# A change to a kernel

A Trainium2 kernel in Tile. Each change is traced through the code before it is run; then its result is given, and at the end why.

## The inputs

From the reference program:

~~~python
kernel_name = 'mk_adj_resnorm_d2_adj_256_068f74'
~~~

The reference program's inputs, by name, type and shape:

~~~text
x: float32 [2708, 256]
adj: float32 [2708, 2708]
L0_gnn_W1: float32 [64, 256]
L0_gnn_W2: float32 [64, 64]
L0_gnn_W3: float32 [64, 256]
L0_gnn_U1: float32 [2, 256, 256]
L0_gnn_U2: float32 [2, 256, 256]
L0_gnn_ln_g: float32 [256]
L0_gnn_ln_b: float32 [256]
L1_gnn_W: float32 [4, 256, 64]
L1_gnn_a: float32 [4, 128, 1]
~~~

## The kernel

This version passes the check below. Parts that the changes do not touch are left out, as marked.

~~~python
from contextlib import ExitStack
import concourse.bass as bass
import concourse.tile as tile
from concourse import mybir
from concourse.masks import make_identity
from concourse._compat import with_exitstack
F32 = mybir.dt.float32
BF16 = mybir.dt.bfloat16
I32 = mybir.dt.int32
AF = mybir.ActivationFunctionType
ALU = mybir.AluOpType
AX = mybir.AxisListType
PSUM = bass.MemoryType.PSUM
P = 128
TOP_P = 0.9
LN_EPS = 1e-5
NEG_SLOPE = 0.2
CHUNK = 512
CHUNKS_0, SORTED_0 = 16, 56
CHUNKS_1, SORTED_1 = 28, 48
SEGS = 7
GUESS = (-15.51493, 1.904322, -0.01908268)
STEP = (0.8376, 6.606, 0.9177, 3.68, 3.28)
JUMP = (0.665, 13.0, 0.2)
NARROW = 26.0
SPEND_FIRST, SPEND_0 = 4, (2, 2, 2, 2, 2, 1)
SPEND_BETWEEN, SPEND_1 = 6, (5, 5, 4, 5, 5, 4)
HELD = 8
LN2 = 0.6931471805599453
Z_LOW, Z_HIGH = 1e-25, 1e30
@with_exitstack
def kernel_body(
    ctx: ExitStack,
    tc: tile.TileContext,
    x: bass.AP,
    adj: bass.AP,
    adjT: bass.AP,
    w1T: bass.AP,
    w2T: bass.AP,
    w3T: bass.AP,
    u1T: bass.AP,
    u2T: bass.AP,
    ln_g: bass.AP,
    ln_b: bass.AP,
    gat_w: bass.AP,
    gat_a: bass.AP,
    out: bass.AP,
):
    nc = tc.nc
    N, D = x.shape
    DA = w1T.shape[1]
    STEPS = u1T.shape[0]
    H, _, FO = gat_w.shape
    DC = D // P
    NT = (N + P - 1) // P
    rows = [P] * 16 + [110] * 6
    assert sum(rows) == N and len(rows) == NT
    off = [sum(rows[:t]) for t in range(NT + 1)]
    chunks = [(c, min(CHUNK, N - c)) for c in range(0, N, CHUNK)]
    groups = []
    for t in range(NT):
        if groups and len(groups[-1]) < 4 and rows[groups[-1][0]] == rows[t]:
            groups[-1].append(t)
        else:
            groups.append([t])
    assert STEPS == 2 and DC == 2 and DA == 64 and H * FO == D
    const = ctx.enter_context(tc.tile_pool(name="const", bufs=1))
    small = ctx.enter_context(tc.tile_pool(name="small", bufs=4))
    def by_tile(dst, src, nt0=0, nt1=NT):
        t = nt0
        while t < nt1:
            u = t
            while u < nt1 and rows[u] == rows[t]:
                u += 1
            nc.sync.dma_start(
                dst[: rows[t], t - nt0 : u - nt0, :],
                src[off[t] : off[u]].rearrange("(t p) d -> p t d", p=rows[t]),
            )
            t = u
    xe = const.tile([P, NT, D + 1], F32, name="xe")
    nc.gpsimd.memset(xe[:, :, D : D + 1], 1.0)
    wx = const.tile([P, DC, D + 2 * H], F32, name="wx")
    ident = const.tile([P, P], F32, name="ident")
    make_identity(nc, ident)
    offdiag = const.tile([P, P], F32, name="offdiag")
    nc.vector.tensor_scalar(offdiag, ident, -1.0, 1.0, op0=ALU.mult, op1=ALU.add)
    minus_half = const.tile([P, 1], F32, name="minus_half")
    nc.gpsimd.memset(minus_half, -0.5)
    bad = const.tile([1, 1], I32, name="bad")
    def load_x():
        step = 4
        for t0 in range(0, NT, step):
            by_tile(xe[:, t0:, 0:D], x, t0, min(t0 + step, NT))
    def layernorm(dst, src, m):
        st = small.tile([P, 6], F32, name="ln_st")
        nc.vector.bn_stats(st[:m], src)
        mv = small.tile([P, 2], F32, name="ln_mv")
        nc.vector.bn_aggr(mv[:m], st[:m])
        ve = small.tile([P, 1], F32, name="ln_ve")
        nc.gpsimd.tensor_scalar(ve[:m], mv[:m, 1:2], LN_EPS, None, op0=ALU.add)
        rs = small.tile([P, 1], F32, name="ln_rs")
        nc.gpsimd.tensor_tensor(rs[:m], ve[:m], minus_half[:m], op=ALU.pow)
        nc.vector.tensor_scalar(
            dst, src, mv[:m, 0:1], rs[:m], op0=ALU.subtract, op1=ALU.mult
        )
    def weigh(acc, e, m, value, pool, ps, copies, between=None):
        def turned(n):
            grp = groups[n]
            tr = ps.tile([P, 4, P], F32, name="tr")
            for q, t in enumerate(grp):
                nc.tensor.transpose(
                    tr[: rows[t], q, :m], e[:m, off[t] : off[t + 1]], ident[:m, :m]
                )
            eT = pool.tile([P, 4, P], F32, name="eT")
            copy = copies[n % len(copies)]
            k = rows[grp[0]]
            copy(eT[:k, : len(grp), :m], tr[:k, : len(grp), :m])
            return eT
        ahead = turned(0)
        for n, grp in enumerate(groups):
            eT = ahead
            if n + 1 < len(groups):
                ahead = turned(n + 1)
            for q, t in enumerate(grp):
                nc.tensor.matmul(
                    acc, eT[: rows[t], q, :m], value(t),
                    start=(t == 0), stop=(t == NT - 1),
                )
            if between:
                between(n)
    def general_layer0():
        with ExitStack() as l0:
            rowp = l0.enter_context(tc.tile_pool(name="rowp", bufs=2))
            w0 = l0.enter_context(tc.tile_pool(name="w0", bufs=1))
            w1_sb = w0.tile([P, DC, DA], F32, name="w1_sb")
            w3_sb = w0.tile([P, DC, DA], F32, name="w3_sb")
            w2_sb = w0.tile([P, DA], F32, name="w2_sb")
            u_sb = w0.tile([P, STEPS, 2, DC, D], F32, name="u_sb")
            g_sb = w0.tile([P, D], F32, name="g_sb")
            b_sb = w0.tile([P, D], F32, name="b_sb")
            load_x()
            nc.scalar.dma_start(w1_sb, w1T.rearrange("(c p) e -> p c e", p=P))
            nc.scalar.dma_start(w3_sb, w3T.rearrange("(c p) e -> p c e", p=P))
            for s in range(STEPS):
                nc.scalar.dma_start(w2_sb[s * DA : (s + 1) * DA, :], w2T)
            for s in range(STEPS):
# ... lines 147 to 150 left out
            NB = 24
            halves = w0.tile([P, NB], F32, name="halves")
            for k in range(NB):
                nc.gpsimd.memset(halves[:, k : k + 1], 2.0 ** (-k))
            keep = l0.enter_context(tc.tile_pool(name="keep", bufs=1))
            ep = l0.enter_context(tc.tile_pool(name="ep", bufs=2))
            wk = l0.enter_context(tc.tile_pool(name="wk", bufs=1))
            tpp = l0.enter_context(tc.tile_pool(name="tpp", bufs=4))
            adjp = l0.enter_context(tc.tile_pool(name="adjp", bufs=2))
            ps_lg = l0.enter_context(tc.tile_pool(name="ps_lg", bufs=2, space=PSUM))
            ps_tr = l0.enter_context(tc.tile_pool(name="ps_tr", bufs=2, space=PSUM))
            ps_ac = l0.enter_context(tc.tile_pool(name="ps_ac", bufs=2, space=PSUM))
            ps_sm = l0.enter_context(tc.tile_pool(name="ps_sm", bufs=2, space=PSUM))
            qT = keep.tile([P, N], F32, name="qT")
            kT = keep.tile([P, N], F32, name="kT")
            xf1 = keep.tile([P, NT, D], F32, name="xf1")
            xa1 = keep.tile([P, NT, D], F32, name="xa1")
            rinv = keep.tile([P, NT], F32, name="rinv")
            def project(s, t, src):
                m = rows[t]
                lo, hi = s * DA, (s + 1) * DA
                tp = ps_sm.tile([P, DC, P], F32, name="sm")
                for c in range(DC):
                    nc.tensor.transpose(tp[:, c, :m], src[:m, c * P : (c + 1) * P], ident[:m, :m])
                xT = rowp.tile([P, DC, P], F32, name="xT")
                nc.scalar.copy(xT[:, :, :m], tp[:, :, :m])
                pj = ps_sm.tile([P, 3, P], F32, name="sm")
                for n, w in enumerate((w1_sb, w3_sb)):
                    for c in range(DC):
                        nc.tensor.matmul(
                            pj[lo:hi, n, :m], w[:, c, :], xT[:, c, :m],
                            start=(c == 0), stop=(c == DC - 1),
                        )
                h1 = rowp.tile([P, P], F32, name="h1")
                nc.scalar.copy(h1[lo:hi, :m], pj[lo:hi, 0, :m])
                nc.scalar.copy(kT[lo:hi, off[t] : off[t + 1]], pj[lo:hi, 1, :m])
                nc.tensor.matmul(
                    pj[lo:hi, 2, :m], w2_sb[lo:hi, :], h1[lo:hi, :m], start=True, stop=True
                )
                nc.scalar.copy(qT[lo:hi, off[t] : off[t + 1]], pj[lo:hi, 2, :m])
            def scores(s, t):
                m = rows[t]
                lo, hi = s * DA, (s + 1) * DA
                e = ep.tile([P, N], F32, name="e")
                for c0, w in chunks:
                    lg = ps_lg.tile([P, CHUNK], F32, name="lg")
                    nc.tensor.matmul(
                        lg[:m, :w], qT[lo:hi, off[t] : off[t + 1]], kT[lo:hi, c0 : c0 + w],
                        start=True, stop=True,
                    )
                    nc.scalar.copy(e[:m, c0 : c0 + w], lg[:m, :w])
                nmx = small.tile([P, 1], F32, name="nmx")
                nc.vector.tensor_reduce(nmx[:m], e[:m], axis=AX.X, op=ALU.max, negate=True)
                z = small.tile([P, 1], F32, name="z")
                nc.scalar.activation(e[:m], e[:m], AF.Exp, bias=nmx[:m], accum_out=z[:m])
                tau = small.tile([P, 1], F32, name="tau")
                nc.vector.tensor_scalar(tau[:m], z[:m], TOP_P, None, op0=ALU.mult)
                return e, tau
            def top_p(t, e, tau):
                m = rows[t]
                cand = small.tile([P, 1], F32, name="cand")
                mass = small.tile([P, 1], F32, name="mass")
                hit = small.tile([P, 1], F32, name="hit")
                nc.vector.memset(cand, 2.0 ** (-15 + 8))
                def evaluate():
                    scr = wk.tile([P, N], F32, name="scr")
                    nc.vector.scalar_tensor_tensor(
                        scr[:m], e[:m], cand[:m], e[:m],
                        op0=ALU.is_ge, op1=ALU.mult, accum_out=mass[:m],
                    )
                jumps = [8, 4, 2, 1]
                for k, j in enumerate(jumps):
                    evaluate()
                    nxt = jumps[k + 1] if k + 1 < len(jumps) else 0
                    up, down = 2.0 ** nxt, 2.0 ** (nxt - j)
                    nc.vector.tensor_scalar(
# ... lines 227 to 231 left out
                bits = small.tile([P, NB], F32, name="bits")
                nc.vector.tensor_scalar(bits[:m], halves[:m], cand[:m], None, op0=ALU.mult)
                nc.vector.tensor_add(cand[:m], cand[:m], bits[:m, 1:2])
                for k in range(1, NB):
# ... lines 236 to 250 left out
                same = wk.tile([P, N], BF16, name="same")
                n_same = small.tile([P, 1], F32, name="n_same")
                nc.vector.tensor_scalar(
                    same[:m], e[:m], theta[:m], None,
                    op0=ALU.is_equal, op1=ALU.add, accum_out=n_same[:m],
                )
                ntheta = small.tile([P, 1], F32, name="ntheta")
                nc.vector.tensor_scalar(ntheta[:m], theta[:m], -1.0, None, op0=ALU.mult)
                rth = small.tile([P, 1], F32, name="rth")
                nc.vector.reciprocal(rth[:m], theta[:m])
                above = small.tile([P, 1], F32, name="above")
# ... lines 262 to 264 left out
                need = small.tile([P, 1], F32, name="need")
# ... lines 266 to 268 left out
                count = wk.tile([P, N], F32, name="scr")
# ... lines 270 to 279 left out
                rden = small.tile([P, 1], F32, name="rden")
                nc.vector.reciprocal(rden[:m], mass[:m])
                return rden
            def attend(t, e, rden, cur, dst):
                m = rows[t]
                ac = ps_ac.tile([P, CHUNK], F32, name="ac")
                weigh(ac[:m, :D], e, m, lambda j: cur[: rows[j], j, 0:D],
                      tpp, ps_tr, [nc.scalar.copy])
                nc.scalar.activation(dst, ac[:m, :D], AF.Copy, scale=rden[:m])
            def walk(s, t, dst):
                m = rows[t]
                blk = adjp.tile([P, NT, P], F32, name="blk")
                by_tile(blk[:, :, :m], adjT[:, off[t] : off[t + 1]])
                cur, w = (xe, D + 1) if s == 0 else (xf1, D)
                ac = ps_ac.tile([P, CHUNK], F32, name="ac")
                for j in range(NT):
                    nc.tensor.matmul(
                        ac[:m, :w], blk[: rows[j], j, :m], cur[: rows[j], j, 0:w],
                        start=(j == 0), stop=(j == NT - 1),
                    )
                r = rinv[:m, t : t + 1]
                if s == 0:
                    rsum = small.tile([P, 1], F32, name="rsum")
                    nc.vector.tensor_scalar(rsum[:m], ac[:m, D : D + 1], 1.0, None, op0=ALU.add)
                    nc.vector.reciprocal(r, rsum[:m])
                own = rowp.tile([P, D], F32, name="own")
                nc.vector.tensor_add(own[:m], ac[:m, :D], cur[:m, t, 0:D])
                nc.vector.tensor_scalar(dst, own[:m], r, None, op0=ALU.mult)
            def finish(t, xf2, xa2):
                m = rows[t]
                terms = (xf1[:m, t, :], xa1[:m, t, :], xf2[:m], xa2[:m])
                yT = rowp.tile([P, STEPS * 2 * DC, P], F32, name="yT")
                for n in range(STEPS):
                    tp = ps_sm.tile([P, 2 * DC, P], F32, name="sm")
                    for k in range(2):
                        for c in range(DC):
                            nc.tensor.transpose(
                                tp[:, k * DC + c, :m],
                                terms[2 * n + k][:, c * P : (c + 1) * P], ident[:m, :m],
                            )
                    nc.scalar.copy(yT[:, 2 * DC * n : 2 * DC * (n + 1), :m], tp[:, :, :m])
                zp = ps_ac.tile([P, CHUNK], F32, name="ac")
                us = u_sb.rearrange("p s k c e -> p (s k c) e")
                for n in range(STEPS * 2 * DC):
                    nc.tensor.matmul(
                        zp[:m, :D], yT[:, n, :m], us[:, n, :],
                        start=(n == 0), stop=(n == STEPS * 2 * DC - 1),
                    )
                xt = xe[:m, t, 0:D]
                hh = rowp.tile([P, D], F32, name="hh")
                nc.vector.tensor_add(hh[:m], zp[:m, :D], xt)
# ... lines 331 to 335 left out
            for t in range(NT):
                project(0, t, xe[:, t, 0:D])
            for s in range(STEPS):
                cur = xe if s == 0 else xa1
                ahead = scores(s, 0)
                for t in range(NT):
# ... lines 342 to 347 left out
                    else:
                        xf = rowp.tile([P, D], F32, name="xf2")
                        xa = rowp.tile([P, D], F32, name="xa2")
# ... lines 351 to 353 left out
                    if s == 0:
                        project(1, t, xa)
                    else:
                        finish(t, xf, xa)
    def fast_layer0():
        l0 = ExitStack()
        w0 = l0.enter_context(tc.tile_pool(name="w0", bufs=1))
        rowp = l0.enter_context(tc.tile_pool(name="rowp", bufs=2))
        keep = l0.enter_context(tc.tile_pool(name="keep", bufs=1))
        HN = N // 2
        HT = NT // 2
# ... lines 365 to 368 left out
        u_sb = w0.tile([P, 2, DC, STEPS, D], F32, name="u_sb")
        wq = w0.tile([P, DC, 2, DA], F32, name="wq")
        wk_sb = w0.tile([P, DC, 2, DA], F32, name="wk_sb")
        g_sb = w0.tile([P, D], F32, name="g_sb")
        b_sb = w0.tile([P, D], F32, name="b_sb")
# ... lines 374 to 381 left out
        def constant(name, value, width=1):
            c = w0.tile([P, width], F32, name=name)
            nc.gpsimd.memset(c, value)
            return c
# ... lines 386 to 390 left out
        place = w0.tile([P, 8], F32, name="place")
# ... lines 392 to 400 left out
        wants = w0.tile([P, NT, SEGS], F32, name="wants")
        haves = w0.tile([P, NT, SEGS], F32, name="haves")
        nc.gpsimd.memset(wants, 0.0)
        nc.gpsimd.memset(haves, 0.0)
        qT = keep.tile([P, N], F32, name="qT")
        yw = keep.tile([P, NT, D], F32, name="yw")
        ba = keep.tile([P, NT, D], F32, name="ba")
        rinv = keep.tile([P, NT], F32, name="rinv")
        dram = l0.enter_context(tc.tile_pool(name="dram", bufs=1, space=bass.MemoryType.DRAM))
        c1 = [dram.tile([P, D], F32, name=f"c1_{t}") for t in range(NT)]
        c2 = [dram.tile([P, D], F32, name=f"c2_{t}") for t in range(NT)]
        sortp = l0.enter_context(tc.tile_pool(name="sortp", bufs=1))
        heldp = l0.enter_context(tc.tile_pool(name="heldp", bufs=HELD))
        finp = l0.enter_context(tc.tile_pool(name="finp", bufs=2))
        ep = l0.enter_context(tc.tile_pool(name="ep", bufs=3))
        wk = l0.enter_context(tc.tile_pool(name="wk", bufs=1))
        kT = [wk.tile([P, HN], F32, name="junk"), keep.tile([P, HN], F32, name="kT1")]
        tpp = l0.enter_context(tc.tile_pool(name="tpp", bufs=3))
        adjp = l0.enter_context(tc.tile_pool(name="adjp", bufs=3))
        ps_lg = l0.enter_context(tc.tile_pool(name="ps_lg", bufs=2, space=PSUM))
        ps_tr = l0.enter_context(tc.tile_pool(name="ps_tr", bufs=2, space=PSUM))
        ps_at = l0.enter_context(tc.tile_pool(name="ps_at", bufs=1, space=PSUM))
        ps_wk = l0.enter_context(tc.tile_pool(name="ps_wk", bufs=1, space=PSUM))
        tmp = ep.tile([P, N], F32, name="e")
# ... lines 425 to 430 left out
        tr = ps_tr.tile([P, 4, P], F32, name="tr")
        for c in range(DC):
            nc.tensor.transpose(tr[:DA, c, :], w1_raw[:, c, :], ident)
        nc.vector.tensor_copy(w1_sb, tr[:DA, 0:DC, :])
        for c in range(DC):
            tr = ps_tr.tile([P, 4, P], F32, name="tr")
            nc.tensor.matmul(
                tr[:, 0, :], w1_sb[:, c, :], w2_sb.rearrange("p h e -> p (h e)"),
                start=True, stop=True,
            )
            nc.vector.tensor_copy(wq[:, c].rearrange("p h e -> p (h e)"), tr[:, 0, :])
        def project(s, t, xT, copy_q, copy_k):
            m = rows[t]
            c0 = off[t]
            pj = ps_tr.tile([P, 4, P], F32, name="tr")
            for n, w in enumerate((wq, wk_sb)):
                for c in range(DC):
                    nc.tensor.matmul(
                        pj[:, n, :m], w[:, c].rearrange("p h e -> p (h e)"), xT[:, c, :m],
                        start=(c == 0), stop=(c == DC - 1),
                    )
            copy_q(qT[:, c0 : c0 + m], pj[:, 0, :m])
            low = max(0, min(HN - c0, m))
            if low:
                copy_k(kT[s][0:DA, c0 : c0 + low], pj[0:DA, 1, :low])
            if low < m:
                copy_k(kT[s][DA:P, c0 + low - HN : c0 + m - HN], pj[DA:P, 1, low:m])
        def turn(src, m, tp, copy):
            xT = rowp.tile([P, DC, P], F32, name="xT")
            for c in range(DC):
                nc.tensor.transpose(
                    tp[:, c, :m], src[:m, c * P : (c + 1) * P], ident[:m, :m]
                )
            copy(xT[:, :, :m], tp[:, 0:DC, :m])
            return xT
        def scores(s, t):
            m = rows[t]
            cols = slice(off[t], off[t + 1])
            e = ep.tile([P, N], F32, name="e")
            halves = e.rearrange("p (h n) -> p h n", h=2)
            zp = small.tile([P, 3], F32, name="zp")
            for n, (c0, w) in enumerate(pieces):
                lg = ps_lg.tile([P, 2, CHUNK], F32, name="lg")
                for h in range(2):
                    part = slice(h * DA, (h + 1) * DA)
                    nc.tensor.matmul(
                        lg[:m, h, :w], qT[part, cols], kT[s][part, c0 : c0 + w],
                        start=True, stop=True,
# ... lines 479 to 488 left out
            tau = new("tau", m)
            nc.gpsimd.tensor_scalar(tau, z, TOP_P, None, op0=ALU.mult)
            return e, z, tau
        def new(name, m):
            return small.tile([P, 1], F32, name=name)[:m]
        def tally(t, e, rth, func, name):
            m = rows[t]
            acc = new(name, m)
            junk = wk.tile([P, HN], F32, name="junk").bitcast(BF16)
            nc.scalar.activation(
                junk[:m], e[:m], func, scale=rth, bias=minus1[:m], accum_out=acc
            )
            return acc
        def survey(t, e, z, tau):
# ... lines 503 to 524 left out
            nc.gpsimd.tensor_scalar(g, g, 1.0 + STEP[0], STEP[3], op0=ALU.add, op1=ALU.min)
            nc.gpsimd.tensor_scalar(g, g, STEP[2], None, op0=ALU.max)
            nc.gpsimd.tensor_tensor(g, g, power[:m], op=ALU.pow)
            nc.gpsimd.tensor_mul(rth1, rth, g)
# ... lines 529 to 533 left out
        def bound(t, e, z, tau, rth, sign, over):
# ... lines 535 to 544 left out
            nc.vector.tensor_scalar(g, g, inv, 1.0 + JUMP[0], op0=ALU.mult, op1=ALU.add)
            nc.vector.tensor_scalar(g, g, JUMP[2], None, op0=ALU.max)
            nc.vector.reciprocal(hi, rth)
            nc.vector.scalar_tensor_tensor(hi, hi, g, g, op0=ALU.mult, op1=ALU.mult)
# ... lines 549 to 551 left out
            scr = wk.tile([P, N], F32, name="scr")
# ... lines 553 to 558 left out
        def candidates(s, t, src):
            m = rows[t]
            size = -(-N // parts[s])
            cand = sortp.tile([P, CHUNKS_1, 8], F32, name="cand")[:m, : parts[s]]
            for n in range(parts[s]):
                if n == parts[s] // 2:
                    yield
                nc.vector.max(cand[:, n, :], src[:m, n * size : min(N, (n + 1) * size)])
            return cand
        def settle(s, t, e, cand, tau):
# ... lines 569 to 573 left out
            work = sortp.tile([P, CHUNKS_1 * 8], F32, name="work")[:m, : parts[s] * 8]
            top = sortp.tile([P, SORTED_0], F32, name="top")[:m, :want]
            for k in range(0, want, 8):
                nc.vector.max(top[:, k : k + 8], work if k else flat)
                if k + 8 < want:
                    nc.vector.match_replace(work, top[:, k : k + 8], work if k else flat, 0.0)
            sums = sortp.tile([P, SORTED_0], F32, name="sums")[:m, :want]
            nc.vector.tensor_tensor_scan(sums, top, top, 0.0, op0=ALU.add, op1=ALU.max)
# ... lines 582 to 587 left out
            nc.vector.tensor_scalar(
                sums, top, nxt, None, op0=ALU.is_gt, op1=ALU.add, accum_out=above
            )
            key = e
            if s:
                yield
                need = new("need", m)
                upto = small.tile([P, SEGS], F32, name="upto")[:m]
# ... lines 596 to 598 left out
                )
                nc.vector.tensor_scalar(work, flat, nxt, None, op0=ALU.is_equal)
                nc.vector.tensor_reduce(
                    haves[:m, t], work.rearrange("p (s k) -> p s k", s=SEGS),
# ... lines 603 to 607 left out
                nc.vector.tensor_sub(upto, haves[:m, t], upto)
                nc.vector.tensor_scalar(wants[:m, t], upto, need, None, op0=ALU.add)
                few = sortp.tile([P, SEGS, 8], F32, name="few")[:m]
                none = sortp.tile([P, SEGS, 8], F32, name="none")[:m]
# ... lines 612 to 614 left out
                )
                nc.vector.tensor_scalar(none, few, -1.0, None, op0=ALU.add)
                nc.vector.scalar_tensor_tensor(
                    few, few, nxt, none, op0=ALU.mult, op1=ALU.add
                )
                yield
                key = wk.tile([P, N], F32, name="scr")
# ... lines 622 to 631 left out
        def search(s, t):
            e, z, tau = yield from scores(s, t)
            if s:
                seen = yield from survey(t, e, z, tau)
                src, rest = bound(t, e, z, tau, *seen)
            else:
                src, rest = e, tau
            yield
            cand = yield from candidates(s, t, src)
            yield
            ready[t] = e, (yield from settle(s, t, e, cand, rest))
        def walks():
            queue = [
                (s, t, j0, j1)
                for s in range(STEPS) for t in range(NT) for j0, j1 in ((0, HT), (HT, NT))
            ]
            def load(s, t, j0, j1):
                m = rows[t]
                blk = adjp.tile([P, NT - HT, P], F32, name="blk")
                by_tile(blk[:, :, :m], adjT[:, off[t] : off[t + 1]], j0, j1)
                return blk
            ahead = load(*queue[0])
            for n, (s, t, j0, j1) in enumerate(queue):
                m = rows[t]
                cur, w = (xe, D + 1) if s == 0 else (yw, D)
                while s and unfinished:
                    yield True
                blk = ahead
                if n + 1 < len(queue):
                    ahead = load(*queue[n + 1])
                if j0 == 0:
                    ac = ps_wk.tile([P, CHUNK], F32, name="walk")
                    if s:
                        ca, cb = (finp.tile([P, D], F32, name=k) for k in ("ca", "cb"))
                        nc.sync.dma_start(ca[:m], c1[t][:m])
                        nc.sync.dma_start(cb[:m], c2[t][:m])
                for j in range(j0, j1):
                    nc.tensor.matmul(
                        ac[:m, :w], blk[: rows[j], j - j0, :m], cur[: rows[j], j, 0:w],
                        start=(j == 0), stop=(j == NT - 1),
                    )
                    if j == NT - 1:
                        doing.append(after_walk0(t, ac) if s == 0 else finish(t, ac, ca, cb))
                        next(doing[-1])
                    yield j == NT - 1
        def after_walk0(t, ac):
            m = rows[t]
            unfinished.add(t)
            xf = rowp.tile([P, D + 1], F32, name="xf")
            nc.vector.tensor_add(xf[:m], ac[:m, : D + 1], xe[:m, t, :])
            nc.vector.reciprocal(rinv[:m, t : t + 1], xf[:m, D : D + 1])
            yield
            tp = ps_tr.tile([P, 4, P], F32, name="tr")
            xT = turn(xf, m, tp, nc.scalar.copy)
            yield
            terms1(t, xT)
            unfinished.remove(t)
        def after_attention0(t, xa):
            yield
            tp = ps_tr.tile([P, 4, P], F32, name="tr")
            xT = turn(xa, rows[t], tp, nc.scalar.copy)
            yield
            project(1, t, xT, nc.scalar.copy, nc.scalar.copy)
            yield
            terms2(t, xT)
        def terms1(t, xT):
            m = rows[t]
            cy = ps_tr.tile([P, 4, P], F32, name="tr").rearrange("p a b -> p (a b)")
            for c in range(DC):
                nc.tensor.matmul(
                    cy[:m], xT[:, c, :m], u_sb[:, 0, c].rearrange("p s e -> p (s e)"),
                    start=(c == 0), stop=(c == DC - 1),
                )
            r = rinv[:m, t : t + 1]
            cs = rowp.tile([P, D], F32, name="cs")
            nc.scalar.activation(cs[:m], cy[:m, 0:D], AF.Copy, scale=r)
            nc.scalar.activation(yw[:m, t, :], cy[:m, D : 2 * D], AF.Copy, scale=r)
            own = rowp.tile([P, D], F32, name="own")
            nc.gpsimd.tensor_scalar(own[:m], yw[:m, t, :], r, None, op0=ALU.mult)
            nc.gpsimd.tensor_add(cs[:m], cs[:m], own[:m])
            nc.gpsimd.tensor_add(cs[:m], cs[:m], xe[:m, t, 0:D])
            nc.gpsimd.dma_start(c1[t][:m], cs[:m])
        def terms2(t, xT):
            m = rows[t]
            cy = ps_tr.tile([P, 4, P], F32, name="tr").rearrange("p a b -> p (a b)")
            for c in range(DC):
                nc.tensor.matmul(
                    cy[:m], xT[:, c, :m], u_sb[:, 1, c].rearrange("p s e -> p (s e)"),
                    start=(c == 0), stop=(c == DC - 1),
                )
            cs = rowp.tile([P, D], F32, name="cs")
            nc.scalar.copy(cs[:m], cy[:m, 0:D])
            nc.scalar.copy(ba[:m, t, :], cy[:m, D : 2 * D])
            nc.gpsimd.dma_start(c2[t][:m], cs[:m])
        def finish(t, ac, ca, cb):
            m = rows[t]
            xt = xe[:m, t, 0:D]
            xw = rowp.tile([P, D], F32, name="xw")[:m]
            nc.scalar.activation(xw, ac[:m, :D], AF.Copy, scale=rinv[:m, t : t + 1])
            yield
            while t not in held:
                yield
            hh = heldp.tile([P, D], F32, name="hh", bufs=4)[:m]
            nc.gpsimd.tensor_add(ca[:m], ca[:m], cb[:m])
            nc.gpsimd.tensor_add(ca[:m], ca[:m], held.pop(t)[:m])
            nc.gpsimd.tensor_add(hh, ca[:m], xw)
            yield
            for last in range(2):
                st, mv = small.tile([P, 6], F32, name="ln_st")[:m], small.tile([P, 2], F32, name="ln_mv")[:m]
                nc.vector.bn_stats(st, hh)
                nc.vector.bn_aggr(mv, st)
                yield
                yield
                ve, rs = new("ln_ve", m), new("ln_rs", m)
                nc.gpsimd.tensor_scalar(ve, mv[:, 1:2], LN_EPS, None, op0=ALU.add)
                nc.gpsimd.tensor_tensor(rs, ve, minus_half[:m], op=ALU.pow)
                yield
                yield
                nc.vector.tensor_scalar(
                    xt if last else hh, hh, mv[:, 0:1], rs, op0=ALU.subtract, op1=ALU.mult
                )
                yield
                yield
                if not last:
                    nc.gpsimd.tensor_mul(hh, hh, g_sb[:m])
                    nc.gpsimd.tensor_add(hh, hh, b_sb[:m])
                    nc.gpsimd.tensor_add(hh, hh, xt)
                    yield
                    yield
        going, doing, unfinished = [], [], set()
        ready, held = {}, {}
        stream = walks()
        owed = [0]
        def advance(parts):
            for g in list(parts):
                if next(g, parts) is parts:
                    parts.remove(g)
        def slot(spend, begin=None):
            advance(going)
            if begin and begin[1] < NT:
                going.append(search(*begin))
                next(going[-1])
            advance(doing)
            owed[0] += spend
            while owed[0] > 0:
                owed[0] -= 1
                if next(stream, True):
                    break
        def step(s, cur, spend):
            for t in range(NT):
                m = rows[t]
                e, rden = ready.pop(t)
                ac = ps_at.tile([P, CHUNK], F32, name="att")
                def between(n):
                    last = n == len(groups) - 1
                    if last:
                        pool = heldp if s else rowp
                        xa = pool.tile([P, D], F32, name=f"xa{s}")
                        nc.scalar.activation(xa[:m], ac[:m, :D], AF.Copy, scale=rden)
                        if s:
                            held[t] = xa
                        else:
                            doing.append(after_attention0(t, xa))
                    slot(spend[n], (s, t + 3) if last else None)
                weigh(ac[:m, :D], e, m, lambda j: cur[: rows[j], j, 0:D],
                      tpp, ps_tr, [nc.scalar.copy], between)
        def layer1_weights():
            tmp = ep.tile([P, N], F32, name="e")
            wg = tmp[:, 0 : DC * D].rearrange("p (c h o) -> p c h o", c=DC, h=H)
            ga = tmp[:, DC * D : DC * D + 2 * D].rearrange("p (h o) -> p h o", h=H)
            pr = tmp[:, DC * D + 2 * D : DC * D + 3 * D].rearrange("p (h o) -> p h o", h=H)
            for c in range(DC):
                nc.scalar.dma_start(
                    wg[:, c], gat_w[:, c * P : (c + 1) * P, :].rearrange("h p o -> p h o")
                )
            nc.scalar.dma_start(
                ga.rearrange("p h o -> p (h o)"),
                gat_a.rearrange("h o u -> (h o u)").partition_broadcast(P),
            )
            for c in range(DC):
                nc.gpsimd.tensor_copy(wx[:, c, 0:D], wg[:, c].rearrange("p h o -> p (h o)"))
                for k in range(2):
                    lo = FO * (1 - k)
                    nc.vector.tensor_mul(pr, wg[:, c], ga[:, :, lo : lo + FO])
                    nc.vector.tensor_reduce(
                        wx[:, c, D + k * H : D + (k + 1) * H], pr, axis=AX.X, op=ALU.add
                    )
        for t in range(NT):
            tp = ps_lg.tile([P, 2, CHUNK], F32, name="lg")
            xT = turn(xe[:, t, 0:D], rows[t], tp[:, 0, :].rearrange("p (c m) -> p c m", m=P),
                      nc.scalar.copy if t % 2 else nc.vector.tensor_copy)
            project(0, t, xT, nc.scalar.copy, nc.vector.tensor_copy)
        slot(0, (0, 0))
        slot(0, (0, 1))
        for n in range(6):
            slot(SPEND_FIRST, (0, 2) if n == 5 else None)
        layer1_weights()
        step(0, xe, SPEND_0)
        while doing:
            slot(SPEND_BETWEEN)
        for t in range(3):
            for n in range(6):
                slot(SPEND_BETWEEN, None if n else (1, t))
                if t == 2:
                    break
        step(1, ba, SPEND_1)
        owed[0] = 0
        while doing:
            slot(NT)
        good = small.tile([P, 2, NT], F32, name="good")
        for s, r in enumerate(sorted_):
            z, nxt, most, above, left = facts[s]
            ok, more = good[:, s, :], small.tile([P, NT], F32, name="more")
            nc.vector.tensor_tensor(ok, most, nxt, op=ALU.is_le)
            nc.vector.scalar_tensor_tensor(
                ok, nxt, 0.0, ok, op0=ALU.is_gt, op1=ALU.mult
            )
            if s:
                nc.vector.tensor_tensor(wants, wants, haves, op=ALU.min)
                nc.vector.tensor_reduce(more, wants, axis=AX.X, op=ALU.max)
                nc.vector.scalar_tensor_tensor(
                    ok, more, 8.0, ok, op0=ALU.is_le, op1=ALU.mult
                )
                nc.vector.tensor_tensor(more, most, nxt, op=ALU.is_equal)
                nc.vector.tensor_add(above, above, left)
                nc.vector.tensor_scalar(above, above, float(r), None, op0=ALU.is_lt)
                nc.vector.tensor_mul(more, more, above)
                nc.vector.scalar_tensor_tensor(
                    ok, more, 0.0, ok, op0=ALU.is_equal, op1=ALU.mult
                )
                nc.vector.scalar_tensor_tensor(
                    ok, left, float(r), ok, op0=ALU.is_lt, op1=ALU.mult
                )
            else:
                nc.vector.tensor_add(more, above, left)
                nc.vector.scalar_tensor_tensor(
                    ok, more, float(r), ok, op0=ALU.is_equal, op1=ALU.mult
                )
            nc.vector.scalar_tensor_tensor(
                ok, z, Z_LOW, ok, op0=ALU.is_gt, op1=ALU.mult
            )
            nc.vector.scalar_tensor_tensor(
                ok, z, Z_HIGH, ok, op0=ALU.is_lt, op1=ALU.mult
            )
        total = small.tile([P, 1], F32, name="total")
        nc.vector.tensor_reduce(
            total, good.rearrange("p s t -> p (s t)"), axis=AX.X, op=ALU.add
        )
        pt = ps_wk.tile([P, CHUNK], F32, name="walk")
        nc.tensor.matmul(pt[0:1, 0:1], total, ones, start=True, stop=True)
        nc.vector.tensor_scalar(
            bad, pt[0:1, 0:1], -1.0, float(2 * NT * P), op0=ALU.mult, op1=ALU.add
        )
        l0.close()
    fast_layer0()
    flag = nc.values_load(bad[0:1, 0:1])
    with tc.If(flag > 0):
        general_layer0()
    with ExitStack() as l1:
        keep = l1.enter_context(tc.tile_pool(name="keep1", bufs=1))
        pp = l1.enter_context(tc.tile_pool(name="pp", bufs=2))
        GT = 8
        spans = [list(range(g, min(g + GT, NT))) for g in range(0, NT, GT)]
        GW = GT * rows[0]
        v = keep.tile([P, NT, H, FO], F32, name="v")
        bj = keep.tile([P, NT, H, 32], F32, name="bj")
        tj = keep.tile([P, NT, H], F32, name="tj")
        s_src = keep.tile([P, NT, H], F32, name="s_src")
        with ExitStack() as pre:
            ps_x = pre.enter_context(tc.tile_pool(name="ps_x", bufs=2, space=PSUM))
            ps_w = pre.enter_context(tc.tile_pool(name="ps_w", bufs=2, space=PSUM))
            for t in range(NT):
                m = rows[t]
                tp = ps_x.tile([P, DC, P], F32, name="tp")
                for c in range(DC):
                    nc.tensor.transpose(
                        tp[:, c, :m], xe[:m, t, c * P : (c + 1) * P], ident[:m, :m]
                    )
                xT = pp.tile([P, DC, P], F32, name="xT")
                nc.scalar.copy(xT[:, :, :m], tp[:, :, :m])
                wp = ps_w.tile([P, D + 2 * H], F32, name="wp")
                for c in range(DC):
                    nc.tensor.matmul(
                        wp[:m], xT[:, c, :m], wx[:, c, :],
                        start=(c == 0), stop=(c == DC - 1),
                    )
                b = small.tile([P, H], F32, name="b_j")
                nc.scalar.activation(b[:m], wp[:m, D : D + H], AF.Exp)
                nc.scalar.activation(
                    tj[:m, t, :], wp[:m, D : D + H], AF.Exp, scale=NEG_SLOPE - 1.0
                )
                nc.vector.tensor_copy(s_src[:m, t, :], wp[:m, D + H : D + 2 * H])
                nc.vector.tensor_tensor(
                    v[:m, t], wp[:m, 0:D].rearrange("p (h o) -> p h o", h=H),
                    b[:m].unsqueeze(2).to_broadcast([m, H, FO]), op=ALU.mult,
                )
                nc.gpsimd.tensor_copy(bj[:m, t], b[:m].unsqueeze(2).to_broadcast([m, H, 32]))
        rp = l1.enter_context(tc.tile_pool(name="rp", bufs=2))
        adjp = l1.enter_context(tc.tile_pool(name="adjp1", bufs=4))
        pj = l1.enter_context(tc.tile_pool(name="pj", bufs=2))
        ps_v = l1.enter_context(tc.tile_pool(name="ps_v", bufs=1, space=PSUM))
        ps_u = l1.enter_context(tc.tile_pool(name="ps_u", bufs=2, space=PSUM))
        def targets(g):
            r = rp.tile([P, H, GW], F32, name="r")
            i0 = off[spans[g][0]]
            for t in spans[g]:
                m = rows[t]
                tr = ps_u.tile([P, H, P], F32, name="aux")
                for h in range(H):
                    nc.tensor.transpose(
                        tr[:, h, :m], s_src[:m, t, h : h + 1].to_broadcast([m, P]),
                        ident[:m, :m],
                    )
                nc.scalar.activation(
                    r[:, :, off[t] - i0 : off[t + 1] - i0], tr[:, :, :m], AF.Exp, scale=1.0 - NEG_SLOPE
                )
            return r
        def neighbours(g, j):
            k = rows[j]
            i0, i1 = off[spans[g][0]], off[spans[g][-1] + 1]
            bar = adjp.tile([P, GW], F32, name="bar")[:k, : i1 - i0]
            nc.sync.dma_start(bar, adjT[off[j] : off[j + 1], i0:i1])
            nc.scalar.activation(bar, bar, AF.Sign)
            if j in spans[g]:
                own = bar[:, off[j] - i0 : off[j + 1] - i0]
                nc.gpsimd.tensor_mul(own, own, offdiag[:k, :k])
                nc.gpsimd.tensor_add(own, own, ident[:k, :k])
            nc.scalar.activation(bar, bar, AF.Square)
            return bar
        def settle(g, val, den):
            for t in spans[g]:
                m = rows[t]
                cols = slice(off[t] - off[spans[g][0]], off[t + 1] - off[spans[g][0]])
                u = ps_u.tile([P, H, P], F32, name="aux")
                for q in range(2):
                    nc.tensor.transpose(u[:m, q, :], val[:, q, cols], ident)
                nc.tensor.transpose(u[:m, 2, :], den[:, cols], ident)
                rden = small.tile([P, H], F32, name="rden")
                nc.vector.reciprocal(
                    rden[:m], u[:m, 2, :].rearrange("p (h o) -> p h o", h=H)[:, :, 0]
                )
                res = pp.tile([P, H, FO], F32, name="res")
# ... lines 974 to 977 left out
                flat = res[:m].rearrange("p h o -> p (h o)")
                nc.gpsimd.tensor_add(flat, flat, xe[:m, t, 0:D])
                o = pp.tile([P, D], F32, name="o")
                layernorm(o[:m], flat, m)
                nc.sync.dma_start(out[off[t] : off[t + 1], :], o[:m])
        r = targets(0)
        due = None
        for g, span in enumerate(spans):
            gw = off[span[-1] + 1] - off[span[0]]
            cuts = [(c, min(CHUNK, gw - c)) for c in range(0, gw, CHUNK)]
            acc = [
                [ps_v.tile([P, CHUNK], F32, name=f"acc{k}_{c}") for c in range(len(cuts))]
                for k in range(3)
            ]
            for j in range(NT):
# ... lines 993 to 1000 left out
                for h in range(H):
                    pt = pj.tile([P, GW], F32, name=f"pt{h}")
# ... lines 1003 to 1007 left out
                    if h % 2 == 1:
                        for c, (c0, w) in enumerate(cuts):
                            for q in range(2):
                                nc.tensor.matmul(
                                    acc[h // 2][c][q * FO : (q + 1) * FO, :w],
                                    v[:k, j, h - 1 + q, :],
                                    pts[h - 1 + q][:k, c0 : c0 + w], **at,
                                )
                for c, (c0, w) in enumerate(cuts):
                    for h in range(H):
                        nc.tensor.matmul(
                            acc[2][c][h * 32 : (h + 1) * 32, :w],
                            bj[:k, j, h, :], pts[h][:k, c0 : c0 + w], **at,
                        )
            r = r_next
            val = pp.tile([P, 2, GW], F32, name="val")
            den = pp.tile([P, GW], F32, name="den")
# ... lines 1025 to 1030 left out
_ARGS = [
    ("x", "x", None),
    ("adj", "adj", None),
    ("adjT", "adj", (1, 0)),
    ("w1T", "L0_gnn_W1", (1, 0)),
# ... lines 1036 to 1038 left out
    ("u2T", "L0_gnn_U2", (0, 2, 1)),
    ("ln_g", "L0_gnn_ln_g", None),
    ("ln_b", "L0_gnn_ln_b", None),
    ("gat_w", "L1_gnn_W", None),
    ("gat_a", "L1_gnn_a", None),
]
_OUT = ((2708, 256), "float32")
def kernel(**inputs):
# ... lines 1047 to 1053 left out
    for name, source, order in _ARGS:
        a = _np.asarray(inputs[source])
        a = _np.ascontiguousarray(a if order is None else a.transpose(order))
        arrays[f"in_{name}_dram"] = a
        args.append(
            nc.dram_tensor(
# ... lines 1060 to 1064 left out
    args.append(nc.dram_tensor("out_0_dram", shape, dt, kind="ExternalOutput").ap())
    with _tile.TileContext(nc) as tc:
        kernel_body(tc, *args)
    r = _run(nc, [arrays], core_ids=[0])
    return r.results[0]["out_0_dram"]
~~~

## The check

Each version is built for the chip and then run in the instruction-level simulator with its race detector on. The run must end, and the outputs must be finite and agree with the reference within bounds. A version can fail by a data race, a semaphore race, a deadlock, NaN or inf, wrong values, a read of memory that it has not written, or a refusal by the build. The simulator fills memory that was never written with NaN and refuses most reads of bytes that still belong to an earlier tile. Tile gives a tile its slot at its first write; tiles of one tag take their slots in the order in which the code first writes them, while other ready work may be reordered; a deadlock over slots is found when the kernel is built.

## Change 1, to the kernel above

~~~diff
--- before.py
+++ after.py
@@ -23,7 +23,7 @@
 STEP = (0.8376, 6.606, 0.9177, 3.68, 3.28)
 JUMP = (0.665, 13.0, 0.2)
 NARROW = 26.0
-SPEND_FIRST, SPEND_0 = 4, (2, 2, 2, 2, 2, 1)
+SPEND_FIRST, SPEND_0 = 3, (2, 2, 2, 2, 2, 1)
 SPEND_BETWEEN, SPEND_1 = 6, (5, 5, 4, 5, 5, 4)
 HELD = 8
 LN2 = 0.6931471805599453
@@ -758,6 +758,7 @@
                     nc.gpsimd.tensor_add(hh, hh, xt)
                     yield
                     yield
+        engines = {nc.tensor.engine, nc.scalar.engine, nc.vector.engine, nc.gpsimd.engine}
         going, doing, unfinished = [], [], set()
         ready, held = {}, {}
         stream = walks()
@@ -821,23 +822,22 @@
             xT = turn(xe[:, t, 0:D], rows[t], tp[:, 0, :].rearrange("p (c m) -> p c m", m=P),
                       nc.scalar.copy if t % 2 else nc.vector.tensor_copy)
             project(0, t, xT, nc.scalar.copy, nc.vector.tensor_copy)
-        slot(0, (0, 0))
-        slot(0, (0, 1))
-        for n in range(6):
-            slot(SPEND_FIRST, (0, 2) if n == 5 else None)
         layer1_weights()
-        step(0, xe, SPEND_0)
-        while doing:
-            slot(SPEND_BETWEEN)
-        for t in range(3):
-            for n in range(6):
-                slot(SPEND_BETWEEN, None if n else (1, t))
-                if t == 2:
-                    break
-        step(1, ba, SPEND_1)
-        owed[0] = 0
-        while doing:
-            slot(NT)
+        with tc.manual_schedule(engines=engines):
+            for n in range(10):
+                slot(SPEND_FIRST if n else 0, (0, n // 4) if n in (0, 4, 9) else None)
+            step(0, xe, SPEND_0)
+            while doing:
+                slot(SPEND_BETWEEN)
+            for t in range(3):
+                for n in range(6):
+                    slot(SPEND_BETWEEN, None if n else (1, t))
+                    if t == 2:
+                        break
+            step(1, ba, SPEND_1)
+            owed[0] = 0
+            while doing:
+                slot(NT)
         good = small.tile([P, 2, NT], F32, name="good")
         for s, r in enumerate(sorted_):
             z, nxt, most, above, left = facts[s]
~~~

### Trace

1. The diff, hunk by hunk.
   - `SPEND_FIRST` goes from 4 to 3. It counts walk matmuls per early slot (tags `blk` and `walk`).
   - `engines` is a new Python set of the tensor, scalar, vector and gpsimd engines. It touches no buffer.
   - `layer1_weights()` moves ahead of all searches. It takes one `ep` tile of tag `e` (3 slots) and writes `wx`.
   - The three opening slot calls become `for n in range(10)`, which begins searches 0, 1, 2 at n = 0, 4, 9.
   - All slots and steps now sit inside `tc.manual_schedule(engines=engines)`. Its natural reading is that the four engines keep the order of the code. Sync is not in the set.

2. Does `ready.pop(0)` still find its entry? `slot` advances `going` first, then begins a search with one `next`. Before, search (0,0) got its first `next`, one advance in the second slot, and six in the loop: 8 in all. Now it gets 1 at n=0 and advances at n=1..9: 10. Search (0,1) gets 1 + 5 + 6 = 12 before `ready.pop(1)`. Search (0,2) gets 1 + 12 = 13. In the body, `(s, t + 3)` begins at the last slot of tile t and also gets 13. Since 8 sufficed for s=0, all of these for s=0 find an entry.

3. Can tag `e` lock when order is fixed? First writes run: setup `tmp` slot 0, layer-1 `tmp` slot 1, e(0,0) slot 2, e(0,1) slot 0, e(0,2) slot 1, e(0,3) slot 2. The last needs e(0,0) released. Its last readers are the transposes in `weigh`, all written before `between(5)`, which begins (0,3). At the old position the layer-1 tile would have come after e(0,2) and before step 0, needing e(0,0), whose readers come later in the code. With fixed order that would lock, and the move removes it.

4. Is `wx` or the layer-1 `tmp` read before it is written? `wg` and `ga` are filled by scalar-queue DMAs from inputs, and `pr` by `tensor_mul`. `wx` columns 0:256 come from gpsimd and the rest from `tensor_reduce`. All readers of `wx` are after layer 0. Operands and engines did not change, and Tile tracks the dependencies.

5. Does the single-slot tag `cand` tie a knot between searches (0,0) and (0,1)? Let `candidates` first run at next number c. Its second half is c+1 and `settle` starts at c+2. The other search reaches c four slots later, at c+4 of the older one, and `advance` runs the older first. For s=0 both printed yields in `settle` lie under `if s`; the left-out lines of `settle` and `scores` are not seen. The bound of 8 nexts says the older search is over by number 8, so c >= 4 closes it completely, and a smaller c needs a hidden yield in `settle` to matter. Later spacings are 5 and then 6. The printed lines show no crossing.

6. PSUM tags in fixed order. `tr` has two slots: each use in `turned`, `turn`, `project`, `terms1` and `terms2` is filled and drained inside one generator stretch, so none stays live across a yield. `att` has one slot: the `AF.Copy` into `xa` is written in `between(5)`, before the next tile's first accumulation. `walk` has one slot: `next(doing[-1])` emits the DVE add or the ACT copy at j=21, before the next walk's first matmul. No PE instruction precedes the drain that it needs.

7. `xT` and `xf` have two slots in `rowp`. `after_attention0` holds its `xT` across two yields, and attentions come every 6 slots. `after_walk0` holds its own across one, and walks end at least about 4 slots apart (22/6 in the between phase, 22/3 at the opening). At most two overlap.

8. Can ACT stop on `xw` (2 slots) because walks run ahead of attention? `xw` of walk t is released only after `held` has t. Matmuls spent: the opening now gives 9*3 = 27 (before 24), step 0 gives 22*11 = 242, the drain of `doing` a few slots of 6, and the three begins 13*6 = 78. That is about 370. Step 1 adds 28 per tile, so after attention t the total is about 398+28t, while s=1 walk t ends at 506+22t. At t=0 the walk is well behind, equality falls near t=18, and at t=21 it is 986 against 968. The lead stays under one tile, so the third `xw` is never due before the first is released. `owed` carries over after a break, so only waits on `unfinished` cost a unit.

9. The reverse: attention ahead of walks. Near t=4 the total is about 510, so one walk is finished and five `xa1` tiles have been made, against 8 slots. `hh` lives from the second `next` of `finish` to the fifteenth, 13 slots. At about 4.7 slots per walk the fourth successor comes some 18 slots later, so 4 slots suffice. `ln_mv` lives 4 slots and two are made per finish, within 4. The final `slot(NT)` loop may end a walk per slot, but by step 8 at most about one remains.

10. `ca` and `cb` load on sync, outside the fixed set, with two slots. A third load waits for `finish`, which depends on attention; the PE matmuls need only `blk`, so sync work may be reordered around it as before. No knot through PE is shown.

11. `kT[0]` shares the one-slot tag `junk` with `tally`. The last s=0 scores start in step 0 at t=18, long before `survey` of s=1, so the order of the code matches. `scr` in s=1 depends on left-out lines of `bound` and `settle`; the s=1 begins keep their spacing of 6. Data values are unaffected: `while s and unfinished` still guards `yw`, and the `while doing` drain precedes scores of s=1.

12. Weighing. The only serious fault class is a slot deadlock from fixed order. The riskiest place is the layer-1 tile of tag `e`, closed by calling `layer1_weights()` before `slot`; next is `cand` at spacing 4, closed in the printed lines by older-first `advance`. Remaining doubt lies in left-out yields. The forecast is that it passes.

Verdict before the run: it passes the check (chance of passing: 69 in 100).

### Result

The version passed the check. It also gave the right result on a Trainium2 chip.

## Why change 1 passed

A near version deadlocked:

~~~text
DeadlockException: Deadlock detected!
Tile cand_588 (needed by I-589, InstMax from kernel.py::566) is waiting for a slot of tag 'cand' (without tag= or offset=, a tile's tag is its name) of pool 'sortp' (bufs=1); all of that tag's slots are held by cand_553.
Tile blk_1009 (needed by I-1010, InstDMACopy from kernel.py::75) is waiting for a slot of tag 'blk' (without tag= or offset=, a tile's tag is its name) of pool 'adjp' (bufs=3); all of that tag's slots are held by blk_633, blk_720, blk_830.
If the tiles on a line above must be live at the same time, raise bufs= for their tag or give some of them another tag.
  line 1068, in kernel: with _tile.TileContext(nc) as tc:
~~~

From that version to this one:

~~~diff
--- before.py
+++ after.py
@@ -24,5 +24,5 @@
 JUMP = (0.665, 13.0, 0.2)
 NARROW = 26.0
-SPEND_FIRST, SPEND_0 = 4, (2, 2, 2, 2, 2, 1)
+SPEND_FIRST, SPEND_0 = 3, (2, 2, 2, 2, 2, 1)
 SPEND_BETWEEN, SPEND_1 = 6, (5, 5, 4, 5, 5, 4)
 HELD = 8
@@ -825,8 +825,6 @@
         layer1_weights()
         with tc.manual_schedule(engines=engines):
-            slot(0, (0, 0))
-            slot(0, (0, 1))
-            for n in range(6):
-                slot(SPEND_FIRST, (0, 2) if n == 5 else None)
+            for n in range(10):
+                slot(SPEND_FIRST if n else 0, (0, n // 4) if n in (0, 4, 9) else None)
             step(0, xe, SPEND_0)
             while doing:
~~~

The place most easily broken is `cand = sortp.tile([P, CHUNKS_1, 8], F32, name="cand")`: `sortp` has `bufs=1`, and `manual_schedule` appears to hold the vector engine to code order. One search writes the first half of `cand`, yields, writes the second half, and yields again in `search`. Only then does `settle` read it, two slots after the first write.

The near version begins `(0, 0)` and `(0, 1)` in consecutive `slot` calls. The younger search's first `nc.vector.max` into `cand` then stands one slot after the older's, ahead of the older's `settle` on the same queue. It needs a slot that only that later `settle` releases. The message fits: `cand_588` waits while `cand_553` holds the slot; likely these are those two searches. The wait of `blk_1009` is likely a consequence.

This version begins searches at `n in (0, 4, 9)`. The younger's first write falls four slots after the older's, and `advance` runs the older first, so the printed `settle` reads precede it. The third search begins 5 slots after the second, and later begins are at least 6 slots apart. The rule, from the code and the message: in fixed order, where both are on the same queue, a one-slot tile's last reader must precede the next tile's first writer.

The kernel before the change also began two searches in consecutive slots, but without `manual_schedule` the ready `settle` could be moved ahead.

The trace in hindsight. Step 5 decided it: first write at c, `settle` from c+2, the younger search at c+4. It met the real risk, though step 12 ranked tag `e` above it. Step 5 leaned on left-out lines of `settle` and `scores`; the pass settles that no hidden yield there causes a crossing at spacing 4. Step 11's doubt over `scr` is settled likewise.

Step 7 has one false count: "walks end at least about 4 slots apart". At 22/6 = 3.67 with carried `owed`, ends at 22, 44 and 66 units fall in slots 4, 8 and 11, so a gap can be 3. `after_walk0` holds `xT` across one yield, so its conclusion stands. Step 3's lock at the old position of `layer1_weights()` is not run.

To carry over. When staggered generators are put under a fixed engine order, compare, for each one-slot tag, the spacing between two begins with the number of yields from the tile's first write to its last read.
